# A change to a kernel

A Trainium2 kernel in raw Bass. Each change is traced through the code before it is run; then its result is given, and at the end why.

## The inputs

From the reference program:

~~~python
kernel_name = 'mk_adj_resnorm_d4_adj_r2_ce3f48'
~~~

The reference program's inputs, by name, type and shape:

~~~text
x: float32 [5120, 64]
adj: float32 [5120, 5120]
L0_gnn_W_u: float32 [64, 64]
L0_gnn_diag_u: float32 [2048]
L0_gnn_par_u: float32 [2]
L0_gnn_W_i: float32 [64, 64]
L0_gnn_diag_i: float32 [3072]
L0_gnn_par_i: float32 [2]
L0_gnn_ln_gamma: float32 [64]
L0_gnn_ln_beta: float32 [64]
L2_gnn_W: float32 [128, 64]
L2_gnn_b: float32 [64]
L3_gnn_weight: float32 [4, 64, 64]
L3_gnn_bias: float32 [64]
~~~

## The kernel

This version passes the check below. Parts that the changes do not touch are left out, as marked.

~~~python
from contextlib import ExitStack
import concourse.bass as bass
from concourse import mybir
F32 = mybir.dt.float32
ALU = mybir.AluOpType
ACT = mybir.ActivationFunctionType
AX = mybir.AxisListType
P = 128
LN_EPS = 1e-5
L2_EPS = 1e-12
def build(nc, x, adj, w_u, diag_u, par_u, w_i, diag_i, par_i, gamma, beta, l2_w, l2_b, l3_w, l3_b, out):
    N, F = x.shape
    BLK = 512
    NB = N // BLK
    TB = BLK // P
    NT = N // P
    UB = diag_u.shape[0] // BLK
    UT = UB * TB
    SWEEPS = 6
    HEAD = (0,) + (SWEEPS - 1) * (2,)
    SLOW_ENDS = (1, 2)
    QUICK_ENDS = (3, 4)
    LATE_HEAD = 2
    REACH = 12
    HOLD, HELD = (3, 5), 3
    HT = TB // 2
    RING, NAT, NAT_FAR = 12, 6, 2
    SLOTS = 16
    BLOCKS = NB * NB
    COLUMN = NB // 2
    LATE = 8
    assert NB % 2 == 0 and RING >= NB + 2 and RING + NAT - NAT_FAR == SLOTS
    at_dram = nc.dram_tensor("a_transposed", [NB, NB, P, TB * BLK], F32, kind="Internal").ap()
    a_blocks = adj.rearrange("(t p) j -> p t j", p=P)
    x_rows = x.rearrange("(t p) f -> p t f", p=P)
    out_rows = out.rearrange("(t p) f -> p t f", p=P)
    ctx = ExitStack()
    with ctx:
        def sb(name, shape, dt=F32):
            return ctx.enter_context(nc.sbuf_tensor(name, shape, dt))
        def pb(name):
            return ctx.enter_context(nc.psum_tensor(name, [P, BLK], F32))
        def sem(name):
            return ctx.enter_context(nc.semaphore(name))
        blk = sb("blk", [P, SLOTS, TB, BLK])
        rows = sb("rows", [P, NT, F])
        part = sb("part", [P, N])
        row_part = sb("row_part", [P, NT, NB])
        inv_deg = sb("inv_deg", [P, NT])
        u_rows = sb("u_rows", [P, TB, F])
        u_turned = sb("u_turned", [P, BLK])
        x_turned = u_turned[0:F, :]
        ta, tb_, tc, centred = (sb(f"temp{k}", [P, TB, F]) for k in range(4))
# ... lines 54 to 74 left out
        with nc.sbuf_tensor("nat_far", [P, NAT_FAR, TB, BLK], F32) as nat_far, \
                nc.sbuf_tensor("e", [P, NT, F], F32) as e_rows:
            pass
        vectors = sb("vectors", [P, NT, 2, F])
        base = sb("base", [P, NT, F])
        ps_t = [pb(f"ps_turn{k}") for k in range(TB)]
        ps_u = [pb(f"ps_u{k}") for k in range(2)]
        ps_h = [pb(f"ps_h{k}") for k in range(2)]
        back_halves = [ps[:, :].rearrange("p (t h f) -> p t f h", t=TB, h=2) for ps in ps_u]
        ps_both = ps_u
        ps_last_h = ps_h + [ps_u[1], ps_t[3]]
        ps_own = [ps_h, [ps_u[0], ps_t[2]]]
        yw = [[ps_t[n][:, :].rearrange("p (t k f) -> p t k f", t=TB, k=2)[:, :, k, :] for k in range(2)]
              for n in range(2)]
        yw_wide = [ps_t[n][:, :].rearrange("p (t g) -> p t g", t=TB) for n in range(2)]
        y_halves = [ps_t[n][:, :].rearrange("p (t h f) -> p t f h", t=TB, h=2) for n in range(2)]
        ps_xt = ps_t[3]
        xw = [ps_t[2][:, 0:HT * P].rearrange("p (t f) -> p t f", t=HT),
              ps_t[3][:, HT * P:TB * P].rearrange("p (t f) -> p t f", t=HT)]
        x_in_turned = [u_turned[:, 0:HT * P], part[:, 0:HT * P]]
        diag_in = ps_u[0][:, 0:NT]
        xw_even = ps_u[1][:, 0:HT * F].rearrange("p (t f) -> p t f", t=HT)
        xw_odd = [ps[:, HT * P:HT * P + HT * F].rearrange("p (t f) -> p t f", t=HT) for ps in ps_h]
        consts_loaded = sem("consts_loaded")
        par_loaded = sem("par_loaded")
        weights_loaded = sem("weights_loaded")
        w_i_loaded = sem("w_i_loaded")
        x_loaded = [sem(f"x_loaded{i}") for i in range(NB)]
        ident_ready = sem("ident_ready")
        diag_turned = sem("diag_turned")
        x_closed = sem("x_closed")
        xt_ready = sem("xt_ready")
        xt_copied = sem("xt_copied")
        xw_ready = sem("xw_ready")
        xw_used = sem("xw_used")
        e_ready = sem("e_ready")
        nat_loaded = [sem(f"nat_loaded{k}") for k in range(NAT)]
        nat_summed = sem("nat_summed")
        u_added = sem("u_added")
        u_copied = sem("u_copied")
        u_back = sem("u_back")
        u_ready = sem("u_ready")
        turned = sem("turned")
        at_evacuated = sem("at_evacuated")
        at_stored = [sem(f"at_stored{k}") for k in range(RING)]
        multiplied = sem("multiplied")
        h_added = sem("h_added")
        last_h_done = sem("last_h_done")
        hy_ready = sem("hy_ready")
        raw_loaded = [sem(f"raw_loaded{k}") for k in range(SLOTS)]
        block_done = sem("block_done")
        own_copied = sem("own_copied")
        kept = sem("kept")
        own_added = sem("own_added")
        last_added = sem("last_added")
        y_added = sem("y_added")
        y_back = sem("y_back")
        y_used = sem("y_used")
        var_ready = sem("var_ready")
        pow_ready = sem("pow_ready")
        rows_ready = sem("rows_ready")
        out_ready = sem("out_ready")
        stored = sem("stored")
        block = ctx.enter_context(nc.Block())
        N_CONSTS, N_WEIGHTS = 4, 22
        N_ROOTS = 6 * NB
        BASES = (1, 2)
        def at(s, r):
            return NB - 1 - r if s % 2 == 0 else r
        BOTH, END, BEGIN, LAST = range(4)
        SPLIT = 4
        blocks = []
        after, mid, ahead = {}, {}, {}
        def then(what, s, r, where=None):
            after.setdefault(len(blocks), []).append((what, s, r))
            if where is not None:
                where.setdefault(len(blocks), []).append((what, s, r))
        for s in range(SWEEPS):
            head = HEAD[s]
# ... lines 154 to 163 left out
            else:
                def diagonal(rows):
                    for r in rows:
                        blocks.append((s, r, r, BEGIN))
                        then("keep", s, r)
                for c in range(head):
                    diagonal([c])
                    blocks += [(s, r, c, BEGIN) for r in range(c + 1, head + 1)]
                    if c == 0 and s == LATE_HEAD:
                        then("turn", s, head, ahead)
                late = [head]
                for r in range(head + 1, NB - 1 if s in SLOW_ENDS else NB):
                    blocks += [(s, r, q, BOTH) for q in range(r - 1)]
                    if r % 2 == 1 and head + 2 < r < NB - 1:
                        diagonal(late)
                        late = []
# ... lines 180 to 205 left out
        for s in BASES:
            for r in range(NB):
# ... lines 208 to 213 left out
                else:
                    b = turn_at[s + 1, 0] - 1
                mid.setdefault(b, []).append(("turn_x", s, r))
                mid.setdefault(b + 1, []).insert(0, ("times_x", s, r))
                after.setdefault(b, []).append(("copy_x", s, r))
                events = after.setdefault(b + 1, [])
                if ("turn", s + 1, 0) in events:
                    events.insert(events.index(("turn", s + 1, 0)), ("base", s, r))
                else:
                    events.append(("base", s, r))
        group = [(("both", "both", "own", "last")[which], s, r) for s, r, q, which in blocks]
        def opens(b):
            return group[b] not in group[:b]
        def closes(b):
            return group[b] not in group[b + 1:]
        in_both = [(s, r) for s in range(1, SWEEPS - 1) for r in range(HEAD[s] + 1, NB)]
        def n_kept(s, r):
            return sum(k <= (s, r) for k in in_both)
        def nat_slot(n):
            return RING + n % NAT if n % NAT < NAT - NAT_FAR else None
        def nat(n):
            return nat_far[:, n % NAT - (NAT - NAT_FAR)] if nat_slot(n) is None else blk[:, nat_slot(n)]
        left_turned = {n % RING: n for n in range(BLOCKS - RING, BLOCKS)}
        left_nat = {nat_slot(n): n for n in range(BLOCKS - NAT, BLOCKS) if nat_slot(n) is not None}
        spans, span_of = [[(i, NB - 1), []] for i in range(NB)], []
        for b, (s, r, q, which) in enumerate(blocks):
            key = at(s, r), at(s, q)
            found = [n for n in range(len(spans)) if spans[n][0] == key
                     and (n < NB and not spans[n][1]
                          or spans[n][1] and (b - spans[n][1][-1] <= REACH or s in HOLD and q < r <= HELD))]
            if found:
                spans[found[-1]][1].append(b)
                span_of.append(found[-1])
            else:
                span_of.append(len(spans))
                spans.append([key, [b]])
        slot_of = [(BLOCKS - NB + i) % RING for i in range(NB)]
        last_use = [0] * SLOTS
        for slot in range(SLOTS):
            if slot in left_nat:
                last_use[slot] = left_nat[slot] - 2 * BLOCKS
            elif left_turned[slot] < BLOCKS - NB:
                last_use[slot] = left_turned[slot] - BLOCKS
            else:
                last_use[slot] = spans[left_turned[slot] % NB][1][-1]
        loads = []
        load_no = [0] * NB
        for key, its in spans[NB:]:
            slot = min(range(SLOTS), key=lambda n: last_use[n])
            assert last_use[slot] < its[0]
            slot_of.append(slot)
            loads.append((key, slot, last_use[slot]))
            load_no.append(sum(1 for l in loads if l[1] == slot))
            last_use[slot] = its[-1]
        def raw(slot):
            return blk[:, slot]
        def half(k):
            return slice(k % 2 * F, (k % 2 + 1) * F)
        def y_parts(s, r):
            return slice(0, P) if s == SWEEPS - 1 or r <= HEAD[s] else half(s - 1)
        @block.sync
        def _(sp):
            for n in range(BLOCKS):
                j, i = divmod(n, NB)
                if j == 0:
                    tiles = slice(i * TB, (i + 1) * TB)
                    sp.dma_start(rows[:, tiles, :], x_rows[:, tiles, :]).then_inc(x_loaded[i], 16)
                if n >= NAT:
                    sp.wait_ge(turned, TB * (n - NAT + 1))
                    sp.wait_ge(u_added, n - NAT + 1)
                    sp.wait_ge(nat_summed, n - NAT + 1)
                sp.dma_start(nat(n), a_blocks[:, i * TB:(i + 1) * TB, j * BLK:(j + 1) * BLK])\
                    .then_inc(nat_loaded[n % NAT], 16)
            n_there = [0] * RING
            def wait_stored(n):
                if n_there[n % RING] < n // RING + 1:
                    n_there[n % RING] = n // RING + 1
                    sp.wait_ge(at_stored[n % RING], 16 * n_there[n % RING])
            for (i, j), slot, b in loads:
                wait_stored(NB * j + i)
                if slot < RING:
                    wait_stored(left_turned[slot])
                if b >= 0:
                    sp.wait_ge(block_done, b + 1)
                elif slot < RING:
                    sp.wait_ge(multiplied, left_turned[slot] + 1)
                else:
                    sp.wait_ge(turned, TB * (left_nat[slot] + 1))
                    sp.wait_ge(u_added, left_nat[slot] + 1)
                    sp.wait_ge(nat_summed, left_nat[slot] + 1)
                sp.dma_start(raw(slot).rearrange("p t n -> p (t n)"), at_dram[i, j])\
                    .then_inc(raw_loaded[slot], 16)
            for r in range(NB):
                sp.wait_ge(out_ready, r + 1)
                i = at(SWEEPS - 1, r)
                sp.dma_start(out_rows[:, i * TB:(i + 1) * TB, :], rows[:, i * TB:(i + 1) * TB, :])\
                    .then_inc(stored, 16)
            sp.wait_ge(stored, 16 * NB)
        @block.gpsimd
        def _(pool):
            nc.gpsimd.memset(ident[:, :], 0.0).then_inc(ident_ready, 1)
            pool.wait_ge(ident_ready, 1)
            nc.gpsimd.affine_select(out=ident[:, :], in_=ident[:, :], compare_op=ALU.not_equal, fill=1.0,
                                    base=0, pattern=[[-1, P]], channel_multiplier=1).then_inc(ident_ready, 1)
            with pool.Fori(0, N_ROOTS) as n:
                pool.wait_ge(var_ready, n + 1)
                nc.gpsimd.tensor_tensor(power_out[:, :], power_in[:, :], minus_half[:, :], ALU.pow)\
                    .then_inc(pow_ready, 1)
        @block.scalar
        def _(act):
            def const(dst, src, loaded=consts_loaded):
                act.dma_start(dst, src).then_inc(loaded, 16)
            const(par[:, 0, :], par_u.partition_broadcast(P), par_loaded)
            const(par[:, 1, :], par_i.partition_broadcast(P), par_loaded)
# ... lines 328 to 331 left out
            for h in range(2):
                const(w0[half(h), 1, :], w_i, w_i_loaded)
            act.wait_ge(ident_ready, 2)
            nc.scalar.activation(first_copy[:, :], ident[:, 0:1], ACT.Copy)
            def load_rows_of_l0():
                for k, v in enumerate((gamma, beta, l2_b, l3_b)):
                    const(vec[:, k, :], v.partition_broadcast(P), weights_loaded)
            def load_x_weights():
                for h in range(2):
                    const(w2x[half(h), 0, :], l2_w[0:F, :], weights_loaded)
                    const(w2x[half(h), 1, :], l2_w[F:2 * F, :], weights_loaded)
                    const(w3x[half(h), 0, :], l3_w[0], weights_loaded)
                    const(w3x[half(h), 1, :], l3_w[3], weights_loaded)
                    const(w3x[half(h), 2, :], l3_w[2], weights_loaded)
            def load_turn_weights():
                for h in range(2):
                    const(twice[half(h), 0, :], l2_w[F:2 * F, :], weights_loaded)
                    const(twice[half(h), 1, :], l3_w[3], weights_loaded)
                    for k in range(2):
                        const(wide[half(h), k, 1, :], l3_w[k + 1], weights_loaded)
            def store(n):
                j, i = divmod(n, NB)
                act.wait_ge(at_evacuated, TB * (n + 1))
                act.dma_start(at_dram[i, j], blk[:, n % RING].rearrange("p t n -> p (t n)"))\
                    .then_inc(at_stored[n % RING], 16)
            def n_stored(n):
                return max(0, n + 1 - max(0, LATE - n // NB))
            for n in range(BLOCKS):
                if n >= RING:
                    act.wait_ge(multiplied, n - RING + 1)
                    act.wait_ge(at_stored[n % RING], 16 * (n // RING))
                for t in range(TB):
                    act.wait_ge(turned, TB * n + t + 1)
                    nc.scalar.activation(blk[:, n % RING, t, :], ps_t[t][:, :], ACT.Copy)\
                        .then_inc(at_evacuated, 1)
                    if t == 0 and n % 2 == 1:
                        for k in range(n_stored(n - 2), n_stored(n)):
                            if k < n:
                                store(k)
                if n % 2 == 1 and n_stored(n) == n + 1:
                    store(n)
                if n == NB + 1:
                    load_rows_of_l0()
                if n == NB + 5:
                    load_x_weights()
                if n == NB + 9:
                    load_turn_weights()
            def keep_own(b, s, r):
                act.wait_ge(block_done, b)
                act.wait_ge(y_back, NB * s + r + 1)
                i = at(s, r)
                parts = half(s - 1) if (s, r) in in_both else slice(0, P)
                nc.scalar.activation(part[parts, i * BLK:(i + 1) * BLK], ps_own[s == 0][r % 2][parts, :],
                                     ACT.Copy).then_inc(own_copied, 1)
            for b in sorted(after):
                for what, s, r in after[b]:
                    if what == "keep":
                        keep_own(b, s, r)
                    if what == "copy_x":
                        m = NB * (s - BASES[0]) + r
                        act.wait_ge(rows_ready, NB * s + r + 1)
                        nc.scalar.activation(x_close[:, :, :],
                                             vectors[:, at(s, r) * TB:(at(s, r) + 1) * TB, s % 2, :],
                                             ACT.Copy).then_inc(x_closed, 1)
                        if m > 0:
                            act.wait_ge(xw_ready, NB * s + r)
                        act.wait_ge(xt_ready, NB * s + r + 1)
                        nc.scalar.activation(u_turned[:, 0:HT * P], ps_xt[:, 0:HT * P], ACT.Copy)\
                            .then_inc(xt_copied, 1)
        @block.tensor
        def _(pe):
            pe.wait_ge(ident_ready, 2)
            def turn_diag():
                pe.wait_ge(consts_loaded, 16 * N_CONSTS)
                pe.matmul(diag_in, diag_flat[:, :], ident[0:NT, 0:NT], start=True, stop=True)\
                    .then_inc(diag_turned, 1)
            def turn_x_in(i):
                pe.wait_ge(x_loaded[i], 16)
                if i > 1:
                    pe.wait_ge(xw_used, i - 1)
                for u in range(HT):
                    mm = pe.transpose(ps_h[i % 2][:, u * P:(u + 1) * P],
                                      rows[:, i * TB + 2 * u:i * TB + 2 * u + 2, :].rearrange("p t f -> p (t f)"),
                                      ident[:, :])
                mm.then_inc(xt_ready, 1)
            def times_w(i):
                pe.wait_ge(xt_copied, i + 1)
                if i > 0:
                    pe.wait_ge(xw_used, i)
                pe.wait_ge(w_i_loaded if i >= UB else consts_loaded, 32 if i >= UB else 16 * N_CONSTS)
                for t in range(TB):
                    xw_t = (xw_even if t % 2 == 0 else xw_odd[i % 2])[:, t // 2, :]
                    mm = pe.matmul(xw_t, x_in_turned[i % 2][half(t), t // 2 * P:(t // 2 + 1) * P],
                                   w0[half(t), int(i >= UB), :], start=True, stop=True)
                mm.then_inc(xw_ready, 1)
            def turn_block(n):
                pe.wait_ge(nat_loaded[n % NAT], 16 * (n // NAT + 1))
                for t in range(TB):
                    if n > 0:
                        pe.wait_ge(at_evacuated, TB * (n - 1) + t + 1)
                    for c in range(TB):
                        mm = pe.transpose(ps_t[t][:, c * P:(c + 1) * P], nat(n)[:, c, t * P:(t + 1) * P],
                                          ident[:, :])
                    mm.then_inc(turned, 1)
            def u_part(n):
                j, i = divmod(n, NB)
                pe.wait_ge(nat_loaded[n % NAT], 16 * (n // NAT + 1))
                if j == 0:
                    pe.wait_ge(e_ready, i + 1)
                elif j > 1 and i == 0:
                    pe.wait_ge(u_ready, j - 1)
                for c in range(TB):
                    mm = pe.matmul(ps_u[j % 2][half(c), :], e_rows[:, i * TB + c, :], nat(n)[:, c, :],
                                   start=i == 0 and c < 2, stop=i == NB - 1 and c >= TB - 2)
                mm.then_inc(u_added, 1)
            def u_turn_back(j):
                pe.wait_ge(u_copied, j + 1)
                for t in range(TB):
                    mm = pe.transpose(ps_u[j % 2][:, t * P:(t + 1) * P], u_turned[:, t * P:(t + 1) * P], ident[:, :])
                mm.then_inc(u_back, 1)
            def h_part(n):
                pe.wait_ge(u_ready, n // NB + 1)
                pe.wait_ge(at_evacuated, TB * (n + 1))
                if n > 1:
                    pe.wait_ge(h_added, n - 1)
                for t in range(TB):
                    mm = pe.matmul(ps_h[n % 2][half(t), :], u_rows[:, t, :], blk[:, n % RING, t, :],
                                   start=t < 2, stop=t >= TB - 2)
                mm.then_inc(multiplied, 1)
            for k in range(16):
                pe.transpose(ps_t[TB - 1][:, k % TB * P:(k % TB + 1) * P], ident[:, :], ident[:, :])
            turn_x_in(0)
            turn_block(0)
            turn_diag()
            times_w(0)
            turn_x_in(1)
            turn_block(1)
            times_w(1)
            turn_x_in(2)
            turn_x_in(3)
            for p in range(COLUMN):
                for n in (2 * p, 2 * p + 1) if p > 0 else ():
                    turn_block(n)
                    if n + 2 < NB:
                        turn_x_in(n + 2)
                for n in (2 * p, 2 * p + 1):
                    u_part(n)
                    if n + 2 < NB:
                        times_w(n + 2)
            for p in range(COLUMN, BLOCKS // 2):
                u_part(2 * p)
                u_part(2 * p + 1)
                if p % COLUMN == 0:
                    u_turn_back(p // COLUMN - 1)
                turn_block(2 * p)
                turn_block(2 * p + 1)
                if p == BLOCKS // 2 - 1:
                    u_turn_back(NB - 1)
                h_part(2 * p - NB)
                h_part(2 * p + 1 - NB)
            pe.wait_ge(u_ready, NB)
            as_it_is = ident2[:, :]
            TURN = (None, as_it_is, twice[:, 0, :], wide[:, 0].rearrange("p k f -> p (k f)"),
                    wide[:, 1].rearrange("p k f -> p (k f)"), None)
            def turn(s, r):
                i, n = at(s, r), NB * s + r
                if r > 0:
                    pe.wait_ge(y_added, (NB - 1) * (s - 1) + r)
                    if r == NB - 1 and s in SLOW_ENDS:
                        pe.wait_ge(last_added, SLOW_ENDS.index(s) + 1)
                else:
                    pe.wait_ge(own_copied, NB * s)
                    if n_kept(s - 1, NB - 1) > 0:
                        pe.wait_ge(own_added, n_kept(s - 1, NB - 1))
                pe.wait_ge(y_used, n - 1)
                if s in (1, SWEEPS - 1):
                    for t in range(TB):
                        mm = pe.transpose(ps_t[n % 2][:, t * P:(t + 1) * P],
                                          part[:, i * BLK + t * P:i * BLK + (t + 1) * P], ident[:, :])
                    mm.then_inc(y_back, 1)
                    return
                dst = yw_wide[n % 2] if s in (3, 4) else yw[n % 2][0]
                for t in range(TB):
# ... lines 515 to 517 left out
            def turn_x(s, r):
                m = NB * (s - BASES[0]) + r
                pe.wait_ge(x_closed, m + 1)
                if m > 0:
                    pe.wait_ge(xt_copied, NB * s + r)
                    pe.wait_ge(xw_used, NB * s + r)
                else:
                    pe.wait_ge(own_copied, NB)
                for u in range(HT):
                    mm = pe.transpose(ps_xt[:, u * P:(u + 1) * P],
                                      x_close[:, 2 * u:2 * u + 2, :].rearrange("p t f -> p (t f)"), ident[:, :])
                mm.then_inc(xt_ready, 1)
            def times_x(s, r):
                pe.wait_ge(xt_copied, NB * s + r + 1)
                weights = (w2x if s == 1 else w3x)[:, 0:2, :].rearrange("p k f -> p (k f)")
                for t in range(TB):
                    mm = pe.matmul(xw[t % 2][:, t // 2, :],
                                   u_turned[half(t), t // 2 * P:(t // 2 + 1) * P],
                                   weights[half(t)], start=True, stop=True)
                mm.then_inc(xw_ready, 1)
            DO = {"turn": turn, "turn_x": turn_x, "times_x": times_x}
            def multiply_block(b):
# ... lines 540 to 548 left out
                start, stop = opens(b), closes(b)
                if start and group[b][0] == "own":
                    if NB * s + r > 1:
                        pe.wait_ge(own_copied, NB * s + r - 1)
                        n_added = n_kept(s, r - 2) if r > 1 else n_kept(s - 1, NB - 2 + r)
                        if n_added > 0:
                            pe.wait_ge(own_added, n_added)
                elif start and which == LAST:
                    pe.wait_ge(kept, n_kept(s, r - 1))
                elif start:
                    if r == 2 and s - 1 in SLOW_ENDS:
                        pe.wait_ge(last_added, SLOW_ENDS.index(s - 1) + 1)
                    ps, pr = (s, r - 2) if r > 2 else (s - 1, NB - (2 if r == 2 else 1))
                    if ps > 0:
# ... lines 563 to 572 left out
                for t in range(TB):
# ... lines 574 to 576 left out
                    vs = vectors[:, at(s, q) * TB + t]
                    first, last = start and t == 0, stop and t == TB - 1
                    if which == BOTH:
                        left, acc = vs.rearrange("p h f -> p (h f)"), bank[:, :]
                    else:
                        k = s if which == BEGIN else s - 1
                        left = vs[:, k % 2, :]
                        acc = bank[half(t), :]
                        first, last = start and t < 2, stop and t >= TB - 2
                    mm = pe.matmul(acc, left, tiles[:, t, :], start=first, stop=last)
                mm.then_inc(block_done, 1)
            def last_h_part(e):
                if e < 2:
                    pe.wait_ge(h_added, BLOCKS - NB + e - 1)
                elif e >= len(ps_last_h):
                    pe.wait_ge(hy_ready, e - len(ps_last_h) + 1)
                for t in range(TB):
                    mm = pe.matmul(ps_last_h[e % len(ps_last_h)][half(t), :], u_last[:, t, :],
                                   blk[:, (BLOCKS - 1 - e) % RING, t, :],
                                   start=t < 2, stop=t >= TB - 2)
                mm.then_inc(last_h_done, 1)
            row_0 = [[b for b in range(len(blocks)) if blocks[b][0] == 0 and blocks[b][1] == r]
                     for r in range(NB - 2)]
            pe.wait_ge(at_evacuated, TB * BLOCKS)
            last_h_part(0)
            for e in range(NB):
                i = NB - 1 - e
                pe.wait_ge(hy_ready, e + 1)
                if e > 1:
                    pe.wait_ge(y_used, e - 1)
                for t in range(TB):
                    mm = pe.transpose(ps_t[e % 2][:, t * P:(t + 1) * P],
                                      part[:, i * BLK + t * P:i * BLK + (t + 1) * P], ident[:, :])
                mm.then_inc(y_back, 1)
                for k in range(1 if e == 0 else e + 4, min(e + 5, NB)):
                    last_h_part(k)
                for b in row_0[e - 1] if 1 <= e <= NB - 2 else ():
                    multiply_block(b)
            for b in range(len(row_0) * (len(row_0) + 1) // 2, len(blocks)):
                multiply_block(b)
            for what, s, r in mid.get(len(blocks), ()):
                DO[what](s, r)
        @block.vector
        def _(dve):
            V = nc.vector
            V.memset(minus_half[:, :], -0.5)
            dve.wait_ge(ident_ready, 2)
            V.tensor_tensor(ident2[:, :], ident[:, 0:F], ident[:, F:P], ALU.add)
            def by_pairs(t):
                return t[:, :, :].rearrange("p (t k) f -> p k t f", k=2)
            def copy_x_in(i):
                dve.wait_ge(xt_ready, i + 1)
                if i > 1:
                    dve.wait_ge(xw_ready, i - 1)
                V.tensor_copy(x_in_turned[i % 2], ps_h[i % 2][:, 0:HT * P]).then_inc(xt_copied, 1)
            def make_e(i):
                tiles = slice(i * TB, (i + 1) * TB)
                dve.wait_ge(xw_ready, i + 1)
                diag_i = diag[:, tiles].rearrange("p (t k) -> p k t", k=2)
                for k in range(2):
                    V.tensor_tensor(by_pairs(ta)[:, k], (xw_even, xw_odd[i % 2])[k],
                                    diag_i[:, k].unsqueeze(2).broadcast_to([P, HT, F]), ALU.mult)
                dve.drain().then_inc(xw_used, 1)
                V.tensor_tensor(e_rows[:, tiles, :], rows[:, tiles, :], ta[:, :, :], ALU.add).then_inc(e_ready, 1)
                dve.drain()
            def add_h(n):
                cols = slice(n % NB * BLK, (n % NB + 1) * BLK)
                dve.wait_ge(multiplied, n + 1)
                if n < NB:
                    V.tensor_copy(part[:, cols], ps_h[n % 2][:, :]).then_inc(h_added, 1)
                else:
                    V.tensor_tensor(part[:, cols], part[:, cols], ps_h[n % 2][:, :], ALU.add)\
                        .then_inc(h_added, 1)
            def copy_u(j):
                dve.wait_ge(u_added, NB * (j + 1))
                V.tensor_copy(u_turned[:, :], ps_u[j % 2][:, :]).then_inc(u_copied, 1)
            def copy_u_rows(j):
                dve.wait_ge(u_back, j + 1)
                V.reduce_sum((u_rows if j < NB - 1 else u_last)[:, :, :], back_halves[j % 2], AX.X).then_inc(u_ready, 1)
            def sum_rows(n):
                j, i = divmod(n, NB)
                dve.wait_ge(nat_loaded[n % NAT], 16 * (n // NAT + 1))
                V.reduce_sum(row_part[:, i * TB:(i + 1) * TB, j], nat(n), AX.X).then_inc(nat_summed, 1)
            def double_x(i):
                dve.wait_ge(weights_loaded, 16 * N_WEIGHTS)
                x_i = rows[:, i * TB:(i + 1) * TB, :]
                V.scalar_tensor_tensor(out=x_i, in0=x_i, scalar=2.0,
                                       in1=vec[:, 1, :].unsqueeze(1).broadcast_to([P, TB, F]),
                                       op0=ALU.mult, op1=ALU.add)
            copy_x_in(0)
            dve.wait_ge(par_loaded, 32)
            V.tensor_tensor(par_prod[:, :], par[:, :, 0], par[:, :, 1], ALU.mult)
            dve.drain()
            dve.wait_ge(diag_turned, 1)
            V.tensor_scalar(diag[:, 0:UT], diag_in[:, 0:UT], par_prod[:, 0:1], None, ALU.mult)
            V.tensor_scalar(diag[:, UT:NT], diag_in[:, UT:NT], par_prod[:, 1:2], None, ALU.mult)
            dve.drain()
            copy_x_in(1)
            make_e(0)
            sum_rows(0)
            make_e(1)
            for p in range(COLUMN):
                later = [i for i in (2 * p + 2, 2 * p + 3) if i < NB]
                if p > 0:
                    sum_rows(2 * p)
                for i in later:
                    copy_x_in(i)
                sum_rows(2 * p + 1)
                for i in later:
                    make_e(i)
            copy_u(0)
            for p in range(COLUMN, BLOCKS // 2):
                sum_rows(2 * p)
                sum_rows(2 * p + 1)
                if p % COLUMN == 0:
                    copy_u_rows(p // COLUMN - 1)
                if p % COLUMN == COLUMN - 1:
                    copy_u(p // COLUMN)
                if p == BLOCKS // 2 - 1:
                    copy_u_rows(NB - 1)
                add_h(2 * p - NB)
                add_h(2 * p + 1 - NB)
                if 0 <= p - 3 * COLUMN < NB:
                    double_x(p - 3 * COLUMN)
            dve.drain()
            roots = [0]
            def ask_root():
                dve.drain().then_inc(var_ready, 1)
                roots[0] += 1
                return roots[0]
            def over_rows(v):
                return v.unsqueeze(2).broadcast_to([P, TB, F])
            def vec_rows(k):
                return vec[:, k, :].unsqueeze(1).broadcast_to([P, TB, F])
            def rows_of(t, i):
                return t[:, i * TB:(i + 1) * TB]
            def vectors_of(k, i):
                return rows_of(vectors, i)[:, :, k % 2, :]
            def moments(src):
                for t in range(TB):
                    V.bn_stats(stats[:, t, :], src[:, t, :])
                dve.drain()
                for t in range(TB):
                    V.bn_aggr(mean_var[:, t, :], stats[:, t, :])
                dve.drain()
            def norm(src, dst, meanwhile=None):
                moments(src)
                V.tensor_scalar(power_in[:, :], mean_var[:, :, 1], LN_EPS, None, ALU.add)
                asked = ask_root()
                V.tensor_tensor(centred[:, :, :], src[:, :, :], over_rows(mean_var[:, :, 0]), ALU.subtract)
                dve.drain()
                if meanwhile is not None:
                    meanwhile()
                dve.wait_ge(pow_ready, asked)
                V.tensor_tensor(dst, centred[:, :, :], over_rows(power_out[:, :]), ALU.mult)
            def times_plus(dst, left, by_row, right):
                for t in range(TB):
                    V.scalar_tensor_tensor(out=dst[:, t, :], in0=left[:, t, :], scalar=by_row[:, t:t + 1],
                                           in1=right[:, t, :], op0=ALU.mult, op1=ALU.add)
# ... lines 736 to 752 left out
            def end_l1(i, n, meanwhile=None, soon=None):
# ... lines 754 to 764 left out
                dve.drain()
                if soon is not None:
                    soon()
                norm(ta, vectors_of(1, i), meanwhile)
                dve.drain().then_inc(rows_ready, 1)
            def base_l2(i, n):
                dve.wait_ge(xw_ready, n + 1)
                deg_i = rows_of(inv_deg, i).rearrange("p (t k) -> p k t", k=2)
                for k in range(2):
                    V.tensor_tensor(by_pairs(ta)[:, k], xw[k][:, :, F:2 * F],
                                    deg_i[:, k].unsqueeze(2).broadcast_to([P, HT, F]), ALU.mult)
                    V.tensor_tensor(by_pairs(tb_)[:, k], xw[k][:, :, 0:F],
                                    vec[:, 2, :].unsqueeze(1).broadcast_to([P, HT, F]), ALU.add)
                dve.drain().then_inc(xw_used, 1)
                V.tensor_tensor(rows_of(base, i), ta[:, :, :], tb_[:, :, :], ALU.add)
                dve.drain()
            def end_l2(i, n, meanwhile=None, soon=None, at_last=None):
# ... lines 782 to 785 left out
                V.scalar_tensor_tensor(out=ta[:, :, :], in0=tb_[:, :, :], scalar=0.0, in1=tb_[:, :, :],
                                       op0=ALU.max, op1=ALU.mult)
                dve.drain()
                V.reduce_sum(row_sum[:, :], ta[:, :, :], AX.X)
                dve.drain()
                V.tensor_scalar(power_in[:, :], row_sum[:, :], L2_EPS * L2_EPS, None, ALU.max)
                asked = ask_root()
                V.tensor_scalar(tc[:, :, :], tb_[:, :, :], 0.0, None, ALU.max)
                dve.drain()
                if soon is not None:
                    soon()
                if meanwhile is not None:
                    meanwhile()
                dve.wait_ge(pow_ready, asked)
# ... lines 800 to 803 left out
            def base_l3(i, n):
                dve.wait_ge(xw_ready, n + 1)
                for k in range(2):
                    V.tensor_tensor(by_pairs(ta)[:, k], xw[k][:, :, 0:F],
                                    vec[:, 3, :].unsqueeze(1).broadcast_to([P, HT, F]), ALU.add)
                    V.tensor_copy(by_pairs(rows_of(rows, i))[:, k], xw[k][:, :, F:2 * F])
                dve.drain().then_inc(xw_used, 1)
                V.tensor_tensor(rows_of(base, i), ta[:, :, :], vectors_of(2, i), ALU.add)
                dve.drain()
            def end_t1(i, n, meanwhile=None, soon=None):
                dve.wait_ge(y_back, n + 1)
                V.tensor_copy(vectors_of(3, i), yw[n % 2][0]).then_inc(rows_ready, 1)
                V.tensor_tensor(rows_of(base, i), yw[n % 2][1], rows_of(base, i), ALU.add)
                dve.drain().then_inc(y_used, 1)
            def end_t2(i, n, meanwhile=None, soon=None):
                total = rows_of(base, i)
                dve.wait_ge(y_back, n + 1)
                V.scalar_tensor_tensor(out=vectors_of(4, i), in0=yw[n % 2][0], scalar=2.0, in1=rows_of(rows, i),
                                       op0=ALU.mult, op1=ALU.subtract).then_inc(rows_ready, 1)
                V.scalar_tensor_tensor(out=total, in0=yw[n % 2][1], scalar=2.0, in1=total,
                                       op0=ALU.mult, op1=ALU.add)
                dve.drain().then_inc(y_used, 1)
            def end_l3(i, n, meanwhile=None, soon=None):
                dve.wait_ge(y_back, n + 1)
                V.reduce_sum(tc[:, :, :], y_halves[n % 2], AX.X)
                dve.drain().then_inc(y_used, 1)
                V.scalar_tensor_tensor(out=ta[:, :, :], in0=tc[:, :, :], scalar=2.0, in1=rows_of(base, i),
                                       op0=ALU.mult, op1=ALU.add)
                dve.drain()
                norm(ta, rows_of(rows, i), meanwhile)
                dve.drain().then_inc(out_ready, 1)
            ENDS = (None, end_l1, end_l2, end_t1, end_t2, end_l3)
            def add_last_h(e):
                cols = slice((NB - 1 - e) * BLK, (NB - e) * BLK)
                dve.wait_ge(last_h_done, e + 1)
                V.tensor_tensor(part[:, cols], part[:, cols], ps_last_h[e % len(ps_last_h)][:, :], ALU.add)
                dve.drain().then_inc(hy_ready, 1)
            def add_ahead(e):
                for k in range(1 if e == 0 else e + 2, min(e + 3, NB)):
                    add_last_h(k)
# ... lines 844 to 851 left out
            dve.drain()
            V.tensor_scalar(inv_deg[:, :], inv_deg[:, :], 1.0, 1.0, ALU.add, ALU.max)
            dve.drain()
            V.reciprocal(inv_deg[:, :], inv_deg[:, :])
            dve.drain()
            head_at = {(s, r): b + 1 for b, (s, r, q, which) in enumerate(blocks)
                       if which == END and r <= HEAD[s] and closes(b)}
            def add_y(s, r):
                i = at(s, r)
                if r <= HEAD[s]:
                    dve.wait_ge(block_done, head_at[s, r])
                else:
                    dve.wait_ge(block_done, both_at[s, r] if (s, r) in both_at else turn_at[s, r])
                dve.wait_ge(own_copied, NB * s - r)
                if n_kept(s - 1, NB - 1 - r) > 0:
                    dve.wait_ge(own_added, n_kept(s - 1, NB - 1 - r))
                cols, parts = slice(i * BLK, (i + 1) * BLK), y_parts(s, r)
                V.tensor_tensor(part[parts, cols], part[parts, cols], ps_both[r % 2][parts, :], ALU.add)\
                    .then_inc(y_added, 1)
            def add_last(s, r):
                cols = slice(at(s, r) * BLK, (at(s, r) + 1) * BLK)
                dve.wait_ge(y_added, (NB - 1) * (s - 1) + r)
                dve.wait_ge(block_done, turn_at[s, r])
                V.tensor_tensor(part[:, cols], part[:, cols], ps_both[(r + 1) % 2][:, :], ALU.add)\
                    .then_inc(last_added, 1)
            keep_at = {(s, r): b for b, events in after.items() for what, s, r in events if what == "keep"}
            def keep_both(s, r):
                cols, parts = slice(at(s, r) * BLK, (at(s, r) + 1) * BLK), half(s)
                dve.wait_ge(y_back, NB * s + r + 1)
                V.tensor_copy(part[parts, cols], ps_both[r % 2][parts, :]).then_inc(kept, 1)
            def add_own(s, r):
                cols, parts = slice(at(s, r) * BLK, (at(s, r) + 1) * BLK), half(s)
                dve.wait_ge(kept, n_kept(s, r))
                dve.wait_ge(block_done, keep_at[s, r])
                V.tensor_tensor(part[parts, cols], part[parts, cols], ps_own[0][r % 2][parts, :], ALU.add)\
                    .then_inc(own_added, 1)
            done_early = [(SWEEPS - 1, 3), (SWEEPS - 1, 4)]
            for b in sorted(after):
                for what, s, r in after[b]:
                    i, n = at(s, r), NB * s + r
                    if what == "keep" and (s, r) in in_both:
                        add_own(s, r)
                    if what == "both":
# ... lines 895 to 897 left out
                    if what == "turn":
                        early = range(1, HEAD[s] + 1)
                        def first_rows():
                            for k in early:
                                add_y(s, k)
                        if (s, r) in both_at:
                            add_last(s, r)
                        elif r > 0 and r not in early and (s, r) not in done_early:
                            add_y(s, r)
                        if r == 0 and s in QUICK_ENDS:
                            ENDS[s](i, n)
                            first_rows()
                        elif r == 0 and s == SWEEPS - 1:
                            first_rows()
                            ENDS[s](i, n)
                        elif s == SWEEPS - 1 and r == 2:
                            add_y(s, 3)
                            ENDS[s](i, n)
                        elif s == SWEEPS - 1 and r == 3:
                            ENDS[s](i, n, lambda: add_y(SWEEPS - 1, 4))
                        elif s == LATE_HEAD and r == 0:
                            ENDS[s](i, n, lambda: add_y(LATE_HEAD, 1), at_last=lambda: add_y(LATE_HEAD, 2))
                        else:
# ... lines 921 to 923 left out
_INS = ["x", "adj", "L0_gnn_W_u", "L0_gnn_diag_u", "L0_gnn_par_u", "L0_gnn_W_i", "L0_gnn_diag_i", "L0_gnn_par_i",
        "L0_gnn_ln_gamma", "L0_gnn_ln_beta", "L2_gnn_W", "L2_gnn_b", "L3_gnn_weight", "L3_gnn_bias"]
def kernel(**inputs):
# ... lines 927 to 931 left out
    for name in _INS:
        a = np.ascontiguousarray(inputs[name])
        arrays[f"in_{name}"] = a
        args.append(nc.dram_tensor(f"in_{name}", a.shape, mybir.dt.from_np(a.dtype), kind="ExternalInput").ap())
    out = nc.dram_tensor("out_0", arrays["in_x"].shape, F32, kind="ExternalOutput").ap()
    build(nc, *args, out)
    r = run_bass_kernel_spmd(nc, [arrays], core_ids=[0])
    return r.results[0]["out_0"]
~~~

## The check

Each version is built for the chip and then run in the instruction-level simulator with its race detector on. The run must end, and the outputs must be finite and agree with the reference within bounds. A version can fail by a data race, a semaphore race, a deadlock, NaN or inf, wrong values, a read of memory that it has not written, or a refusal by the build. The simulator fills memory that was never written with NaN and refuses most reads of bytes that still belong to an earlier tile. The race detector takes semaphore waits and drains, with what follows from them, as order. Queue order serves between TensorE's matmuls and transposes, except in the row-tile case below; on another engine it does not order a compute instruction's write after an earlier compute instruction's read, whatever the distance. It also counts as data races, when nothing orders them, two engines on one PSUM bank and 32-partition quadrant, reads included; two matmuls from different row tiles of one tiling mode into one bank and quadrant; and two Pool instructions in which different Q7 cores both read or both write the same 16 partitions, the cores being counted from each operand's start partition. A wait on an engine's compute instruction covers its earlier compute instructions. Most reads of SBUF or PSUM bytes last written under another tensor's name are refused, padding included.

## Change 1, to the kernel above

~~~diff
--- before.py
+++ after.py
@@ -24,10 +24,12 @@
     REACH = 12
     HOLD, HELD = (3, 5), 3
     HT = TB // 2
-    RING, NAT, NAT_FAR = 12, 6, 2
+    RING, NAT, NAT_FAR = 12, 7, 3
     SLOTS = 16
     BLOCKS = NB * NB
     COLUMN = NB // 2
+    BY_DVE = list(range(NB + 4, BLOCKS, NB))
+    Q = P // 4
     LATE = 8
     assert NB % 2 == 0 and RING >= NB + 2 and RING + NAT - NAT_FAR == SLOTS
     at_dram = nc.dram_tensor("a_transposed", [NB, NB, P, TB * BLK], F32, kind="Internal").ap()
@@ -115,6 +117,7 @@
         u_back = sem("u_back")
         u_ready = sem("u_ready")
         turned = sem("turned")
+        turned_by_dve = sem("turned_by_dve")
         at_evacuated = sem("at_evacuated")
         at_stored = [sem(f"at_stored{k}") for k in range(RING)]
         multiplied = sem("multiplied")
@@ -233,6 +236,8 @@
             return RING + n % NAT if n % NAT < NAT - NAT_FAR else None
         def nat(n):
             return nat_far[:, n % NAT - (NAT - NAT_FAR)] if nat_slot(n) is None else blk[:, nat_slot(n)]
+        def by_pe(n):
+            return sum(k not in BY_DVE for k in range(n + 1))
         left_turned = {n % RING: n for n in range(BLOCKS - RING, BLOCKS)}
         left_nat = {nat_slot(n): n for n in range(BLOCKS - NAT, BLOCKS) if nat_slot(n) is not None}
         spans, span_of = [[(i, NB - 1), []] for i in range(NB)], []
@@ -273,15 +278,19 @@
             return slice(0, P) if s == SWEEPS - 1 or r <= HEAD[s] else half(s - 1)
         @block.sync
         def _(sp):
+            def wait_read(n):
+                sp.wait_ge(turned, TB * by_pe(n))
+                if n in BY_DVE:
+                    sp.wait_ge(turned_by_dve, BY_DVE.index(n) + 1)
+                sp.wait_ge(u_added, n + 1)
+                sp.wait_ge(nat_summed, n + 1)
             for n in range(BLOCKS):
                 j, i = divmod(n, NB)
                 if j == 0:
                     tiles = slice(i * TB, (i + 1) * TB)
                     sp.dma_start(rows[:, tiles, :], x_rows[:, tiles, :]).then_inc(x_loaded[i], 16)
                 if n >= NAT:
-                    sp.wait_ge(turned, TB * (n - NAT + 1))
-                    sp.wait_ge(u_added, n - NAT + 1)
-                    sp.wait_ge(nat_summed, n - NAT + 1)
+                    wait_read(n - NAT)
                 sp.dma_start(nat(n), a_blocks[:, i * TB:(i + 1) * TB, j * BLK:(j + 1) * BLK])\
                     .then_inc(nat_loaded[n % NAT], 16)
             n_there = [0] * RING
@@ -298,9 +307,7 @@
                 elif slot < RING:
                     sp.wait_ge(multiplied, left_turned[slot] + 1)
                 else:
-                    sp.wait_ge(turned, TB * (left_nat[slot] + 1))
-                    sp.wait_ge(u_added, left_nat[slot] + 1)
-                    sp.wait_ge(nat_summed, left_nat[slot] + 1)
+                    wait_read(left_nat[slot])
                 sp.dma_start(raw(slot).rearrange("p t n -> p (t n)"), at_dram[i, j])\
                     .then_inc(raw_loaded[slot], 16)
             for r in range(NB):
@@ -351,24 +358,27 @@
                         const(wide[half(h), k, 1, :], l3_w[k + 1], weights_loaded)
             def store(n):
                 j, i = divmod(n, NB)
-                act.wait_ge(at_evacuated, TB * (n + 1))
+                act.wait_ge(at_evacuated, TB * by_pe(n))
+                if n in BY_DVE:
+                    act.wait_ge(turned_by_dve, BY_DVE.index(n) + 1)
                 act.dma_start(at_dram[i, j], blk[:, n % RING].rearrange("p t n -> p (t n)"))\
                     .then_inc(at_stored[n % RING], 16)
-            def n_stored(n):
-                return max(0, n + 1 - max(0, LATE - n // NB))
+            def stored_at(n):
+                return n + max(LATE - n // NB, 6 if n in BY_DVE else 0)
             for n in range(BLOCKS):
-                if n >= RING:
+                if n >= RING and n not in BY_DVE:
                     act.wait_ge(multiplied, n - RING + 1)
                     act.wait_ge(at_stored[n % RING], 16 * (n // RING))
                 for t in range(TB):
-                    act.wait_ge(turned, TB * n + t + 1)
-                    nc.scalar.activation(blk[:, n % RING, t, :], ps_t[t][:, :], ACT.Copy)\
-                        .then_inc(at_evacuated, 1)
+                    if n not in BY_DVE:
+                        act.wait_ge(turned, TB * (by_pe(n) - 1) + t + 1)
+                        nc.scalar.activation(blk[:, n % RING, t, :], ps_t[t][:, :], ACT.Copy)\
+                            .then_inc(at_evacuated, 1)
                     if t == 0 and n % 2 == 1:
-                        for k in range(n_stored(n - 2), n_stored(n)):
-                            if k < n:
+                        for k in range(n):
+                            if n - 2 < stored_at(k) <= n:
                                 store(k)
-                if n % 2 == 1 and n_stored(n) == n + 1:
+                if n % 2 == 1 and stored_at(n) <= n:
                     store(n)
                 if n == NB + 1:
                     load_rows_of_l0()
@@ -376,6 +386,9 @@
                     load_x_weights()
                 if n == NB + 9:
                     load_turn_weights()
+            for n in range(BLOCKS):
+                if stored_at(n) >= BLOCKS:
+                    store(n)
             def keep_own(b, s, r):
                 act.wait_ge(block_done, b)
                 act.wait_ge(y_back, NB * s + r + 1)
@@ -428,7 +441,7 @@
                 pe.wait_ge(nat_loaded[n % NAT], 16 * (n // NAT + 1))
                 for t in range(TB):
                     if n > 0:
-                        pe.wait_ge(at_evacuated, TB * (n - 1) + t + 1)
+                        pe.wait_ge(at_evacuated, TB * (by_pe(n) - 2) + t + 1)
                     for c in range(TB):
                         mm = pe.transpose(ps_t[t][:, c * P:(c + 1) * P], nat(n)[:, c, t * P:(t + 1) * P],
                                           ident[:, :])
@@ -451,7 +464,10 @@
                 mm.then_inc(u_back, 1)
             def h_part(n):
                 pe.wait_ge(u_ready, n // NB + 1)
-                pe.wait_ge(at_evacuated, TB * (n + 1))
+                if n in BY_DVE:
+                    pe.wait_ge(turned_by_dve, BY_DVE.index(n) + 1)
+                else:
+                    pe.wait_ge(at_evacuated, TB * by_pe(n))
                 if n > 1:
                     pe.wait_ge(h_added, n - 1)
                 for t in range(TB):
@@ -483,8 +499,9 @@
                 u_part(2 * p + 1)
                 if p % COLUMN == 0:
                     u_turn_back(p // COLUMN - 1)
-                turn_block(2 * p)
-                turn_block(2 * p + 1)
+                for n in (2 * p, 2 * p + 1):
+                    if n not in BY_DVE:
+                        turn_block(n)
                 if p == BLOCKS // 2 - 1:
                     u_turn_back(NB - 1)
                 h_part(2 * p - NB)
@@ -597,7 +614,8 @@
                 mm.then_inc(last_h_done, 1)
             row_0 = [[b for b in range(len(blocks)) if blocks[b][0] == 0 and blocks[b][1] == r]
                      for r in range(NB - 2)]
-            pe.wait_ge(at_evacuated, TB * BLOCKS)
+            pe.wait_ge(at_evacuated, TB * by_pe(BLOCKS - 1))
+            pe.wait_ge(turned_by_dve, len(BY_DVE))
             last_h_part(0)
             for e in range(NB):
                 i = NB - 1 - e
@@ -663,6 +681,20 @@
                 V.scalar_tensor_tensor(out=x_i, in0=x_i, scalar=2.0,
                                        in1=vec[:, 1, :].unsqueeze(1).broadcast_to([P, TB, F]),
                                        op0=ALU.mult, op1=ALU.add)
+            def turn_some(n, pieces):
+                slot = n % RING
+                if 0 in pieces:
+                    dve.wait_ge(nat_loaded[n % NAT], 16 * (n // NAT + 1))
+                    if n >= RING:
+                        dve.wait_ge(multiplied, n - RING + 1)
+                        dve.wait_ge(at_stored[slot], 16 * (n // RING))
+                for k in pieces:
+                    a, b = divmod(k, 4)
+                    tiles_in = nat(n)[a * Q:(a + 1) * Q, :, :].rearrange("p c (t b q) -> p b c t q", t=TB, b=4)[:, b]
+                    tiles_out = blk[b * Q:(b + 1) * Q, slot].rearrange("p t (c a q) -> p a c t q", c=TB, a=4)[:, a]
+                    V.transpose(tiles_out, tiles_in)
+                if 15 in pieces:
+                    dve.drain().then_inc(turned_by_dve, 1)
             copy_x_in(0)
             dve.wait_ge(par_loaded, 32)
             V.tensor_tensor(par_prod[:, :], par[:, :, 0], par[:, :, 1], ALU.mult)
@@ -696,6 +728,9 @@
                     copy_u_rows(NB - 1)
                 add_h(2 * p - NB)
                 add_h(2 * p + 1 - NB)
+                for n in BY_DVE:
+                    if 0 <= p - n // 2 < 3:
+                        turn_some(n, (range(5), range(5, 11), range(11, 16))[p - n // 2])
                 if 0 <= p - 3 * COLUMN < NB:
                     double_x(p - 3 * COLUMN)
             dve.drain()
~~~

### Trace

1. The diff, hunk by hunk.
 - Constants: NAT goes 6 to 7 and NAT_FAR 2 to 3, and `BY_DVE` and `Q` = 32 are added. This touches `nat_far`, `nat_slot`, `nat_loaded` and `left_nat`.
 - New semaphore `turned_by_dve` and new count `by_pe(n)`.
 - sync: `wait_read` replaces two triples of waits.
 - scalar: `store`, `stored_at`, skipped evacuations, and a tail loop of stores.
 - tensor: the `turn_block` wait, the `h_part` wait, skipped turns, and waits before `last_h_part(0)`.
 - vector: `turn_some` writes `blk` ring slots from `nat(n)`, called in the p loop.

2. Which NB? The old `n_stored(n)` leaves `max(0, LATE - n // NB)` blocks unstored. For the last block to be stored, (BLOCKS-1)//NB = NB-1 must reach 8. NB is even and `RING >= NB + 2` gives NB <= 10, so NB = 10. Then N = 5120, NT = 40, BLOCKS = 100, COLUMN = 5, TB = 4, and F = 64 since two halves fill 128 partitions.

3. `BY_DVE = list(range(NB + 4, BLOCKS, NB))` is 14, 24, ..., 94, nine blocks. Ring slots are 2, 0, 10, 8, 6, 4, 2, 0, 10. Does the last one finish? Pieces run at p = n//2, +1 and +2. For 94 that is 47, 48, 49, and the loop ends at p = 49. `range(11, 16)` contains 15, so the drain increments to 9.

4. Counts with `by_pe`. At block 15, by_pe = 15 and `turn_block(15)` waits for 4*13+t+1, which is piece t of PE block number 13 (zero-based), namely block 13. ACT waits turned 4*14+t+1, the 15th PE turn. Block 1 gives t+1, as before. At 99, by_pe = 91 and `at_evacuated` ends at 364, which is what the tail wait asks. These agree.

5. Is `nat(n)` overwritten while the Vector engine still reads it? Load 21 takes residue 0, as 14 did, and calls `wait_read(14)`: turned 56, turned_by_dve 1, u_added 15, nat_summed 15. The drain after piece 15 precedes that increment. Every reader is covered.

6. Can that wait close a cycle? Load 21 needs the Vector engine at the end of p = 9. That pass sums blocks 18 and 19 (loads 18 and 19 are gated on 11 and 12) and adds h 8 and 9 from the PE's p = 9. The PE's p = 9 uses loads 18 and 19 only. Load 21 is wanted at p = 10. For 94 no load of this loop follows. No cycle.

7. Ring slot written by `turn_some(14)`: it waits multiplied 3 (`h_part(2)` read slot 2) and at_stored[2] >= 16. `stored_at(2)` = 10, issued at ACT's n = 11. For 94 the wait is at_stored[10] >= 112, the seven stores 10, 22, 34, 46, 58, 70, 82, and 82 is issued at n = 83. Later pieces follow those waits on the same queue. The slot's next writer, ACT at 26, waits multiplied 15 and the store of 14.

8. Stores. `stored_at(14)` = 14+7 = 21: at t = 0 of ACT's 21, store(14) waits turned_by_dve 1, met at the end of the Vector engine's p = 9, while block 21 turns in p = 10. `stored_at(24)` = 24+6 = 30 goes at n = 31, one p after the Vector engine's last pieces. For 94 it is 100, so the tail loop stores it. For 98, `stored_at` = 98, stored at n = 99; 99 is stored after its pieces. No block is missed or doubled. Two stores on one `at_stored` are separated by the slot writer's wait.

9. The transposes. Input is `nat[a*32+p, c, t*128+b*32+q]`, shape [32, c, t, q]. Output is `blk[b*32+p, slot, t, c*128+a*32+q]`, also [32, c, t, q]. Exchanging p and q inside each 32x32 block gives `blk[b*32+q', t, c*128+a*32+q] = nat[a*32+q, c, t*128+b*32+q']`, the same matrix as the PE transposes. The Trainium skill's "VectorE: DVE Perf Modes" says this engine transposes in 32x32 blocks, SBUF to SBUF, which matches. There is one tensor input, so the quadrant hang rule for two inputs does not arise.

10. Readers of the turned block: `h_part(14)` waits turned_by_dve 1, and `last_h_part` is preceded by turned_by_dve 9. `left_nat` covers 93, 94, 98, 99 in slots 14, 15, 12, 13, and `wait_read(94)` includes the ninth drain. The assertion 12+7-3 = 16 holds.

11. Space. Printed tensors in bytes per partition: blk 16*4*512*4 = 131072, rows 10240, part 20480, row_part 1600, inv_deg 160, u_rows 1024, u_turned 2048, four temps 4096. Sum 170720. The overlay region before was the larger of nat_far+e = 16384+10240 = 26624 and vectors+base = 20480+10240 = 30720. Now nat_far+e = 24576+10240 = 34816. So the peak rises by 4096, to 205536 before lines 54 to 74.

12. Lines 54 to 74 are left out, but the names they must supply are used in print, and those uses fix most sizes: ident 512, ident2 256, u_last 1024, w0 512, twice 512, wide 1024, w2x 512, w3x 768, vec 1024, x_close 1024, diag_flat 512, diag 160. That is 7840. Small ones (par, par_prod, minus_half, power_in, power_out, stats, mean_var, row_sum, first_copy) come to about 220. Total about 8060, before padding.

13. Against the limit: the Trainium skill's "SBUF — State Buffer" gives about 208 KiB usable, 224 less 16 of descriptor scratch. Before: 170720+30720+8060 = 209500, which fits with about 3.5 KB left. After: 205536+8060 = 213596, over by about 600 bytes. Could aliasing among the hidden names save it? They amount to 21 names over 21 left-out lines and are indexed as whole tensors (`x_close[:, :, :]`, `diag_flat[:, :]`). That suggests separate allocations but does not prove it.

14. Overlay names: vectors and base now lie over nat_far's bytes only, while e sits partly beyond them. The printed uses write base before reading it (`base_l2` first). The PE's nat_far reads precede its `y_back`, and the Vector engine drains after the loop. No fault here.

15. Weighing: ordering, counts and the transpose map all close. What stays open is the third far slot, which lifts the allocation at `e` to roughly 213.6 kB against 213.0 kB. The build would meet that before anything runs. The forecast is a refusal for lack of SBUF space, with real doubt because about 600 bytes hang on unseen lines. Should it fit, the riskiest access is the Vector engine's read of `nat(n)` across three passes, closed by `sp.wait_ge(turned_by_dve, BY_DVE.index(n) + 1)`.

Verdict before the run: the build refuses it (chance of passing: 42 in 100).

### Result

The version passed the check.

## Why change 1 passed

A near version deadlocked:

~~~text
DeadlockException: Deadlock detected!
simulate(): machine quiescent with 7 timeline(s) still parked — deadlock:
  The program has branches, so an instruction said to be still to come may never run.
  Core 0: SP is stuck at I-481 (EventSemaphore, just before kernel.py:311): at_stored2 (Sem139) is 128 and must be >= 144. Everything found on this core that adds to it has run; ACT I-2084 (DMACopy, kernel.py:364) is the last in program order.
[cut]
~~~

From that version to this one:

~~~diff
--- before.py
+++ after.py
@@ -365,5 +365,5 @@
                     .then_inc(at_stored[n % RING], 16)
             def stored_at(n):
-                return max(n + LATE - n // NB, n + 6 if n in BY_DVE else 0)
+                return n + max(LATE - n // NB, 6 if n in BY_DVE else 0)
             for n in range(BLOCKS):
                 if n >= RING and n not in BY_DVE:
~~~

The easiest place to break is the store schedule in its last column. The count 144 = 16 * 9 on `at_stored2` belongs to block 98 (98 // 12 = 8, 98 % 12 = 2), so NB is 10.

In the near version `n + LATE - n // NB` gives n - 1 for n of 90 and more. Block 98 gets 97. At n = 97 the scan `for k in range(n)` does not reach 98, and at n = 99 the test `n - 2 < stored_at(k) <= n` reads 97 < 97. The tail loop takes only values of at least BLOCKS. Block 98 is never stored. Slot 2 has eight stores (2, 14, ..., 86), which is 128, and `wait_stored` asks for 144, as the message says. Which of its two calls stood there is not printed. Blocks 90, 92 and 96 are lost the same way.

This version writes `n + max(LATE - n // NB, 6 if n in BY_DVE else 0)`. The 0 now clamps the offset, so `stored_at(98)` is 98 and the store goes out at n = 99; 94 gets 100 and the tail loop issues it. Reuse of the natural slots is held by `turned_by_dve` in `wait_read`, and the ring slots by `multiplied` and `at_stored` in `turn_some`. The rule comes from the code, and the message confirms it.

On a chip. No chip run of this version is shown, and a pass in the simulator leaves that open.

The trace in hindsight. Steps 11 to 13 carried the forecast. The printed part recounts correctly: 205536 bytes, 4096 more than before. But step 12 added about 8060 bytes for allocations inferred from uses, and step 13 let an excess of about 600 bytes decide, while itself saying that separate allocation was not proved. The pass shows that the kernel fits. The printed code could not settle that total in either direction; it supported growth of 4096 bytes and no refusal.

Step 14 is false where it says that vectors and base lie "over nat_far's bytes only". They take 30720 bytes against 24576, so on the layout assumed there `base` reaches 6144 bytes into `e`. That is safe because `copy_u` waits `u_added` for all blocks before the phase that writes `base`.

Step 8 had the right values for 98 and 94, but passed over why 98 is not 97: the clamp at 0, the point on which the near version failed.

To carry over. When a store schedule is rewritten as an issue time per block and scanned in windows, evaluate it where the lateness term goes negative and check that each block falls in exactly one window or in the tail loop. A space total resting on inferred allocations, within a kilobyte of the limit, should not decide a forecast.
